# A change to a kernel

A Trainium2 kernel in Tile. Each change is traced through the code before it is run; then its result is given, and at the end why.

## The reference

~~~python
import numpy as np
import jax
import jax.numpy as jnp
def _softmax(x, axis=-1):
    return jax.nn.softmax(x, axis=axis)
def _gelu(x):
    return jax.nn.gelu(x, approximate=True)
def _silu(x):
    return jax.nn.silu(x)
def _sigmoid(x):
    return jax.nn.sigmoid(x)
def _layernorm(x, axis=-1, eps=1e-05):
    m = jnp.mean(x, axis=axis, keepdims=True)
    v = jnp.var(x, axis=axis, keepdims=True)
    return (x - m) / jnp.sqrt(v + eps)
def _scatter_add(tgt, idx, src, axis=0):
    return tgt.at[idx].add(src)
def _segment_sum(src, seg, n):
    return jax.ops.segment_sum(src, seg, n)
kernel_name = 'mk_cond_seq_d1_seqx_r2_a43de0'
def setup_inputs(seed: int=0):
    np.random.seed(seed)
    _w = jnp.asarray
    def _rec_inputs():
        import jax
        import jax.numpy as jnp
        _rk = jax.random.key(seed)
        x = 1.648e-05 + 1 * jax.random.normal(jax.random.fold_in(_rk, 1), (16, 512, 512), jnp.float32)
        _lenS = 512 - jax.random.randint(jax.random.fold_in(_rk, 7), (16,), 0, max(1, 512 // 4) + 1, jnp.int32)
        _lenS2 = 512 - jax.random.randint(jax.random.fold_in(_rk, 8), (16,), 0, max(1, 512 // 4) + 1, jnp.int32)
        cond_1024 = 0.00191187 + 0.999416 * jax.random.normal(jax.random.fold_in(_rk, 11), (16, 512), jnp.float32)
        _validS = jnp.arange(512)[None, :] < _lenS[:, None]
        _validS2 = jnp.arange(512)[None, :] < _lenS2[:, None]
        _causal = jnp.tril(jnp.ones((512, 512), dtype=bool))
        mask_BxSxSx11_ik0 = jnp.where(jnp.ones((16, 512, 512, 11), dtype=bool), 0, 1).astype(jnp.int32)
        return (x, cond_1024, mask_BxSxSx11_ik0)
    x, cond_1024, mask_BxSxSx11_ik0 = _rec_inputs()
    def _L0_cond_setup():
        import jax, jax.numpy as jnp
        import numpy as np
        NONGT = 20
        H = 16
        NEG = -9000000000000000.0
        def _gat_attention(self_feat, cond_adj, label_bias, Wq, bq, Wk, bk, Wout, bout):
            B, N, F = self_feat.shape
            ng = min(NONGT, N)
            dh = F // H
            kv = self_feat[:, :ng]
            qh = (self_feat @ Wq.T + bq).reshape(B, N, H, dh)
            kh = (kv @ Wk.T + bk).reshape(B, ng, H, dh)
            aff = jnp.einsum('bnhd,bmhd->bnhm', qh, kh) * (1.0 / np.sqrt(dh))
            mask = cond_adj[:, :, None, :] > 0
            aff = jnp.where(mask, aff, NEG) + label_bias[:, :, None, :]
            w = jax.nn.softmax(aff, axis=-1)
            out_t = jnp.einsum('bnhm,bmf->bnhf', w, kv)
            out = jnp.einsum('bnhf,hgf->bnhg', out_t, Wout) + bout.reshape(H, F // H)
            return out.reshape(B, N, F)
        def _forward(v, q, adj, W_self, b_self, w_bias, b_bias, Wq, bq, Wk, bk, Wout, bout):
            adj_f = adj.astype(jnp.float32)
            exp_v = v
            row_zero = exp_v.sum(-1) == 0
            q_exp = jnp.where(row_zero[..., None], 0.0, q[:, None, :])
            vcq = jnp.concatenate([exp_v, q_exp], axis=-1)
            self_feat = vcq @ W_self.T + b_self
            output = self_feat
            for d in range(2):
                A = adj_f if d == 0 else jnp.swapaxes(adj_f, 1, 2)
                A = A[:, :, :NONGT, :]
                cond = A.sum(-1)
                vb = A @ w_bias + b_bias
                output = output + _gat_attention(self_feat, cond, vb, Wq[d], bq[d], Wk[d], bk[d], Wout[d], bout[d])
            rel = jax.nn.relu(output)
            return exp_v + rel
        key = jax.random.key(seed)
        ks = jax.random.split(key, 8)
        B, N, L, F, Q = (128, 36, 11, 512, 512)
        IN = F + Q
        s = 0.02
        return {'v': jax.random.normal(ks[0], (B, N, F), jnp.float32), 'q': jax.random.normal(ks[1], (B, Q), jnp.float32), 'adj': jax.random.randint(ks[2], (B, N, N, L), 0, 2, jnp.int32), 'W_self': jax.random.normal(ks[3], (F, IN), jnp.float32) * s, 'b_self': jnp.zeros((F,), jnp.float32), 'w_bias': jax.random.normal(ks[4], (L,), jnp.float32) * s, 'b_bias': jnp.zeros((), jnp.float32), 'Wq': jax.random.normal(ks[5], (2, F, F), jnp.float32) * s, 'bq': jnp.zeros((2, F), jnp.float32), 'Wk': jax.random.normal(ks[6], (2, F, F), jnp.float32) * s, 'bk': jnp.zeros((2, F), jnp.float32), 'Wout': jax.random.normal(ks[7], (2, H, F // H, F), jnp.float32) * s, 'bout': jnp.zeros((2, F), jnp.float32)}
    _L0_cond_all = _L0_cond_setup()
    _L0_cond_in = {k: v for k, v in _L0_cond_all.items() if k in ('W_self', 'b_self', 'w_bias', 'b_bias', 'Wq', 'bq', 'Wk', 'bk', 'Wout', 'bout')}
    del _L0_cond_all
    return {'x': x, 'cond_1024': cond_1024, 'mask_BxSxSx11_ik0': mask_BxSxSx11_ik0, 'L0_cond_W_self': _L0_cond_in['W_self'], 'L0_cond_b_self': _L0_cond_in['b_self'], 'L0_cond_w_bias': _L0_cond_in['w_bias'], 'L0_cond_b_bias': _L0_cond_in['b_bias'], 'L0_cond_Wq': _L0_cond_in['Wq'], 'L0_cond_bq': _L0_cond_in['bq'], 'L0_cond_Wk': _L0_cond_in['Wk'], 'L0_cond_bk': _L0_cond_in['bk'], 'L0_cond_Wout': _L0_cond_in['Wout'], 'L0_cond_bout': _L0_cond_in['bout']}
def reference(x, cond_1024, mask_BxSxSx11_ik0, L0_cond_W_self, L0_cond_b_self, L0_cond_w_bias, L0_cond_b_bias, L0_cond_Wq, L0_cond_bq, L0_cond_Wk, L0_cond_bk, L0_cond_Wout, L0_cond_bout):
    import jax
    import jax.numpy as jnp
    def _L0_cond_ref(v, q, adj, W_self, b_self, w_bias, b_bias, Wq, bq, Wk, bk, Wout, bout):
        import jax, jax.numpy as jnp
        import numpy as np
        NONGT = 20
        H = 16
        NEG = -9000000000000000.0
        def _gat_attention(self_feat, cond_adj, label_bias, Wq, bq, Wk, bk, Wout, bout):
            B, N, F = self_feat.shape
            ng = min(NONGT, N)
            dh = F // H
            kv = self_feat[:, :ng]
            qh = (self_feat @ Wq.T + bq).reshape(B, N, H, dh)
            kh = (kv @ Wk.T + bk).reshape(B, ng, H, dh)
            aff = jnp.einsum('bnhd,bmhd->bnhm', qh, kh) * (1.0 / np.sqrt(dh))
            mask = cond_adj[:, :, None, :] > 0
            aff = jnp.where(mask, aff, NEG) + label_bias[:, :, None, :]
            w = jax.nn.softmax(aff, axis=-1)
            out_t = jnp.einsum('bnhm,bmf->bnhf', w, kv)
            out = jnp.einsum('bnhf,hgf->bnhg', out_t, Wout) + bout.reshape(H, F // H)
            return out.reshape(B, N, F)
        def _forward(v, q, adj, W_self, b_self, w_bias, b_bias, Wq, bq, Wk, bk, Wout, bout):
            adj_f = adj.astype(jnp.float32)
            exp_v = v
            row_zero = exp_v.sum(-1) == 0
            q_exp = jnp.where(row_zero[..., None], 0.0, q[:, None, :])
            vcq = jnp.concatenate([exp_v, q_exp], axis=-1)
            self_feat = vcq @ W_self.T + b_self
            output = self_feat
            for d in range(2):
                A = adj_f if d == 0 else jnp.swapaxes(adj_f, 1, 2)
                A = A[:, :, :NONGT, :]
                cond = A.sum(-1)
                vb = A @ w_bias + b_bias
                output = output + _gat_attention(self_feat, cond, vb, Wq[d], bq[d], Wk[d], bk[d], Wout[d], bout[d])
            rel = jax.nn.relu(output)
            return exp_v + rel
        return _forward(v, q, adj, W_self, b_self, w_bias, b_bias, Wq, bq, Wk, bk, Wout, bout)
    x = _L0_cond_ref(x, cond_1024, mask_BxSxSx11_ik0, L0_cond_W_self, L0_cond_b_self, L0_cond_w_bias, L0_cond_b_bias, L0_cond_Wq, L0_cond_bq, L0_cond_Wk, L0_cond_bk, L0_cond_Wout, L0_cond_bout)
    return x
_drawn_inputs = setup_inputs
def setup_inputs(seed=0):
    import zlib
    import numpy as np
    out = dict(_drawn_inputs(seed))
    spreads = {'L0_cond_b_self': (0.0, 0.1),
     'L0_cond_bq': (0.0, 0.1),
     'L0_cond_bk': (0.0, 0.1),
     'L0_cond_bout': (0.0, 0.1)}
    factors = {}
    for name, (base, spread) in spreads.items():
        noise = np.random.default_rng([zlib.crc32(name.encode()), seed]).standard_normal(out[name].shape)
        drawn = base * np.exp(spread * noise) if base else spread * noise
        out[name] = jnp.asarray(drawn.astype(out[name].dtype))
    for name, factor in factors.items():
        out[name] = (out[name] * factor).astype(out[name].dtype)
    return out
~~~

## The kernel

This version passes the check below.

~~~python
from contextlib import ExitStack
import concourse.bass as bass
import concourse.tile as tile
from concourse import mybir
from concourse._compat import with_exitstack
F32 = mybir.dt.float32
I32 = mybir.dt.int32
AF = mybir.ActivationFunctionType
ALU = mybir.AluOpType
AX = mybir.AxisListType
P = 128
NEG = -9000000000000000.0
@with_exitstack
def gat_kernel(
    ctx: ExitStack,
    tc: tile.TileContext,
    xT,
    xn,
    xkvT,
    qT,
    adj,
    wsT,
    b_self,
    b_row,
    w_bias,
    b_bias,
    wq,
    bq,
    wkT,
    bk,
    woT,
    bout,
    out,
):
    nc = tc.nc
    B, F, N = xT.shape
    NG, L = adj.shape[3], adj.shape[4]
    H, DH = 16, 32
    C = F // P
    HL = P // DH
    NT = N // P
    BM = B * NG
    S = 2 * NG
    W = H * S
    J = W // 32
    SCALE = float(1.0 / DH**0.5)
    PSUM = bass.MemoryType.PSUM
    DRAM = bass.MemoryType.DRAM
    const = ctx.enter_context(tc.tile_pool(name="const", bufs=1))
    dram = ctx.enter_context(tc.tile_pool(name="dram", bufs=1, space=DRAM))
    load = ctx.enter_context(tc.tile_pool(name="load", bufs=2))
    sfp = ctx.enter_context(tc.tile_pool(name="sfp", bufs=3))
    msk = ctx.enter_context(tc.tile_pool(name="msk", bufs=2))
    ps_s = ctx.enter_context(tc.tile_pool(name="ps_s", bufs=2, space=PSUM))
    ps_acc = ctx.enter_context(tc.tile_pool(name="ps_acc", bufs=4, space=PSUM))
    ws_v = const.tile([P, C, F], F32, name="ws_v")
    qw = const.tile([P, C, B], F32, name="qw")
    bo = const.tile([P, C], F32, name="bo")
    wb_sb = const.tile([P, L], F32, name="wb_sb")
    bb_sb = const.tile([P, 1], F32, name="bb_sb")
    g0 = const.tile([P, C, W], F32, name="g0")
    cq_d = dram.tile([B, H, 2, NG], F32, name="cq_d")
    vw_d = dram.tile([2, BM, F], F32, name="vw_d")
    bd_d = dram.tile([B, 32, HL, 2, C, DH], F32, name="bd_d")
    g_d = dram.tile([2 * C, P, B - 2, W // 2], F32, name="g_d")
    g1_d = dram.tile([2 * C, P, W // 2], F32, name="g1_d")
    nz_d = dram.tile([B, N], F32, name="nz_d")
    xs, xns, rss, adjs, nzs, sfs, cqs, gs, vds = {}, {}, {}, {}, {}, {}, {}, {}, {}
    adds, fulls, wts, outs, held, sf_ps, conds, prods = {}, {}, {}, [], [None], {}, {}, {}
    def load_x(b):
        xs[b] = load.tile([P, C, N], F32, tag="x", name=f"x{b}", bufs=4)
        nc.sync.dma_start(xs[b], xT[b].rearrange("(c p) n -> p c n", p=P))
    def load_xn(b, h):
        t = xns[b, h] = load.tile([P, 2, F], F32, tag="xn", name=f"xn{b}_{h}")
        nc.sync.dma_start(t, xn[b].rearrange("(p j) f -> p j f", j=4)[:, 2 * h : 2 * h + 2])
    def load_adj(b, h):
        t = adjs[b, h] = load.tile([P, 2, S * L], I32, tag="adj", name=f"adj{b}_{h}", bufs=3)
        nc.sync.dma_start(
            t, adj[b, h * 2 * P : (h + 1) * 2 * P].rearrange("(t p) d m l -> p t (d m l)", p=P)
        )
    def load_cq(b):
        cqs[b] = load.tile([P, H, S], F32, tag="cq", name=f"cq{b}")
        nc.sync.dma_start(
            cqs[b].rearrange("p h m -> p (h m)"),
            cq_d[b : b + 1].rearrange("b h d m -> b (h d m)").partition_broadcast(P),
        )
    def load_keys(b):
        gs[b] = gp.tile([P, C, W], F32, tag="g", name=f"g{b}")
        src = g1_d if b == 1 else g_d[:, :, b - 2]
        nc.sync.dma_start(gs[b].rearrange("p c (a w) -> p (c a) w", a=2), src.rearrange("x p w -> p x w"))
    def load_values(b):
        vds[b] = gp.tile([P, HL, 2, C, DH], F32, tag="vd", name=f"vd{b}")
        for q in range(4):
            nc.sync.dma_start(vds[b][bass.ts(q, 32)], bd_d[b])
    def blocks():
        vv = vw_d.rearrange("d (b m) (e w) -> d b m e w", m=NG, e=HL)
        bb = bd_d.rearrange("b r e i c g -> b r e i (c g)")
        for e in range(HL):
            for i in range(2):
                j = (e * S) // 32 + i
                for d in range(2):
                    lo = max(e * S + d * NG, 32 * j)
                    hi = min(e * S + (d + 1) * NG, 32 * j + 32)
                    if lo < hi:
                        m, r = lo - e * S - d * NG, lo - 32 * j
                        nc.sync.dma_start(bb[:, r : r + hi - lo, e, i], vv[d, :, m : m + hi - lo, e])
    def row_sum(b, j):
        if j == 0:
            rss[b] = msk.tile([P, 4], F32, tag="rs", name=f"rs{b}")
        t = xns[b, j // 2]
        nc.scalar.activation(t[:, j % 2], t[:, j % 2], AF.Identity, accum_out=rss[b][:, j : j + 1])
    def row_mask(b):
        t = msk.tile([P, 4], F32, tag="nz4", name=f"nz4_{b}")
        nc.vector.tensor_scalar(t, rss[b], 0.0, None, ALU.not_equal)
        nc.sync.dma_start(nz_d[b].rearrange("(p j) -> p j", j=4), t)
    def load_nz(b):
        nzs[b] = load.tile([P, N], F32, tag="nz", name=f"nz{b}")
        nc.sync.dma_start(nzs[b], nz_d[b : b + 1].partition_broadcast(P))
    def self_feat(b, fc, half=None):
        if half != 1:
            if fc == 0:
                sfs[b] = sfp.tile([P, C, N], F32, tag="sf", name=f"sf{b}")
            held[0] = ps_acc.tile([P, 512], F32, tag="acc", name=f"ps_sf{b}_{fc}")
        ps = held[0]
        for k in range(C) if half is None else range(2 * half, 2 * half + 2):
            nc.tensor.matmul(
                ps[:, :N], ws_v[:, k, bass.ts(fc, P)], xs[b][:, k],
                start=(k == 0), stop=(k == C - 1),
            )
        if half != 0:
            sf_ps[b, fc] = ps
    def self_copy(b, fc):
        nc.vector.scalar_tensor_tensor(
            sfs[b][:, fc], nzs[b], qw[:, fc, b : b + 1], sf_ps.pop((b, fc))[:, :N], ALU.mult, ALU.add
        )
    def mask_mul(b, h):
        a = adjs[b, h]
        p = prods[b, h] = msk.tile([P, 2 * S, L], F32, tag="prod", name=f"prod{b}_{h}", bufs=1)
        nc.scalar.copy(p.rearrange("p m l -> p (m l)"), a.rearrange("p t m -> p (t m)"))
        nc.gpsimd.tensor_mul(p, p, wb_sb.unsqueeze(1).to_broadcast([P, 2 * S, L]))
    def mask_count(b, h):
        a = adjs.pop((b, h))
        cond = conds[b, h] = msk.tile([P, 2 * S], F32, tag="cond", name=f"cond{b}_{h}")
        nc.vector.tensor_reduce(cond, a.rearrange("p t (m l) -> p (t m) l", l=L), AX.X, ALU.add)
        nc.vector.tensor_scalar(cond, cond, 0.0, NEG, ALU.is_le, ALU.mult)
    def mask_add(b, h):
        nm = 2 * S
        lb = msk.tile([P, nm], F32, tag="lb", name=f"lb{b}_{h}")
        nc.vector.tensor_reduce(lb, prods.pop((b, h)), AX.X, ALU.add)
        add = msk.tile([P, nm], F32, tag="add", name=f"add{b}_{h}")
        nc.vector.scalar_tensor_tensor(add, conds.pop((b, h)), bb_sb, lb, ALU.add, ALU.add)
        adds[b, h] = add.rearrange("p (t m) -> p t m", t=2)
    def full_add(b, nt):
        f = fulls[b, nt] = msk.tile([P, H * S], F32, tag="full", name=f"full{b}_{nt}").rearrange(
            "p (h m) -> p h m", m=S
        )
        nc.gpsimd.tensor_add(
            f, cqs[b], adds[b, nt // 2][:, nt % 2].unsqueeze(1).to_broadcast([P, H, S])
        )
    def scores(b, nt, a, ps):
        g = gs[b].rearrange("p c (a w) -> p c a w", a=2)
        for k in range(C):
            nc.tensor.matmul(
                ps[:, a, : W // 2], sfs[b][:, k, bass.ts(nt, P)], g[:, k, a],
                start=(k == 0), stop=(k == C - 1),
            )
    full = [P, 2, H, NG]
    def weigh(b, nt, ps):
        pw = ps[:, :, : W // 2]
        p4 = pw.rearrange("p a (h m) -> p a h m", m=NG)
        nc.vector.tensor_add(pw, pw, fulls.pop((b, nt)).rearrange("p (a h) m -> p a (h m)", a=2))
        mx = work.tile([P, 2, H], F32, tag="mx", name=f"mx{b}_{nt}")
        nc.vector.tensor_reduce(mx, p4, AX.X, ALU.max)
        s = work.tile(full, F32, tag="s", name=f"s{b}_{nt}", bufs=3)
        nc.vector.tensor_sub(s, p4, mx.unsqueeze(3).to_broadcast(full))
        return s
    def expo(s):
        sw = s.rearrange("p a h m -> p (a h m)")
        nc.scalar.activation(sw, sw, AF.Exp)
    def normal(b, nt, s):
        sm = work.tile([P, 2, H], F32, tag="sm", name=f"sm{b}_{nt}")
        nc.vector.tensor_reduce(sm, s, AX.X, ALU.add)
        nc.vector.reciprocal(sm, sm)
        nc.gpsimd.tensor_mul(s, s, sm.unsqueeze(3).to_broadcast(full))
    def turn(b, nt, s):
        if nt == 0:
            wts[b] = work.tile([P, NT, W], F32, tag="wt", name=f"wt{b}")
        nc.vector.transpose(wts[b][:, nt], s.rearrange("p a h m -> p (a h m)"))
    def attend(b, cs, banks):
        for n, c in enumerate(cs):
            for i in range(2):
                for e in range(HL):
                    j = c * HL * S // 32 + e * S // 32 + i
                    for q in range(4):
                        r = bass.ts(q, 32)
                        nc.tensor.matmul(
                            banks[q][bass.ts(e, DH), bass.ts(n, P)].rearrange("p (t n) -> p t n", t=NT),
                            vds[b][r, e, i, c], wts[b][r, :, bass.ts(j, 32)],
                            start=(i == 0), stop=(i == 1),
                        )
    def quarter(t, q):
        return t.rearrange("p c (t q n) -> p (c t) q n", t=NT, q=4)[:, :, q]
    def finish(b, o, c0, nch, banks):
        c = slice(c0, c0 + nch)
        for q in range(4):
            nc.vector.tensor_add(
                quarter(o[:, c], q), banks[q][:, : nch * P].rearrange("p (a n) -> p a n", n=32),
                quarter(sfs[b][:, c], q),
            )
        for k in range(c0, c0 + nch):
            nc.scalar.activation(o[:, k], o[:, k], AF.Relu, bias=bo[:, k : k + 1])
    def residual(b, c, o):
        nc.gpsimd.tensor_add(o[:, c], o[:, c], xs[b][:, c])
        outs.append((b, c, o))
    def store():
        for b, c, o in outs:
            nc.sync.dma_start(out[b, bass.ts(c, P)], o[:, c])
        outs.clear()
    with tc.tile_pool(name="setup", bufs=1) as sp:
        wq_sb = sp.tile([P, 2, C, F], F32, name="wq_sb")
        wo_sb = sp.tile([P, 2, C, F], F32, name="wo_sb")
        khT = sp.tile([P, 2 * C, BM], F32, name="khT")
        kvT = sp.tile([P, C, BM], F32, name="kvT")
        q_sb = sp.tile([P, C, B], F32, name="q_sb")
        bs_sb = sp.tile([P, C], F32, name="bs_sb")
        bk_sb = sp.tile([P, 2, C], F32, name="bk_sb")
        bq_sb = sp.tile([P, 2, C], F32, name="bq_sb")
        bo_sb = sp.tile([P, 2, C], F32, name="bo_sb")
        bqw = sp.tile([P, 2, C], F32, name="bqw")
        zero = sp.tile([P, F // 2], F32, name="zero")
        bqbd = sp.tile([P, 2, C, DH], F32, name="bqbd")
        with tc.tile_pool(name="setup_k", bufs=1) as sk, tc.manual_schedule():
            ws_q = sk.tile([P, C, F], F32, name="ws_q")
            wk_sb = sk.tile([P, 2, C, F], F32, name="wk_sb")
            xkv = sk.tile([P, C, BM], F32, name="xkv")
            nzk = sk.tile([P, BM], F32, name="nzk")
            rsk = sk.tile([P, BM], F32, name="rsk")
            ones = sk.tile([P, P], F32, name="ones")
            br_sb = sk.tile([P, F], F32, name="br_sb")
            bqt = sk.tile([P, F], F32, name="bqt")
            for k in range(C):
                nc.sync.dma_start(xkv[:, k], xkvT[k * P : (k + 1) * P])
                nc.sync.dma_start(ws_v[:, k], wsT[k * P : (k + 1) * P])
            nc.sync.dma_start(q_sb, qT.rearrange("(c p) b -> p c b", p=P))
            nc.sync.dma_start(ws_q, wsT[F:].rearrange("(c p) f -> p c f", p=P))
            for sb, src in ((bs_sb, b_self), (bk_sb, bk), (bq_sb, bq), (bo_sb, bout)):
                nc.scalar.dma_start(sb, src)
            nc.scalar.dma_start(wb_sb, w_bias.partition_broadcast(P))
            nc.scalar.dma_start(bb_sb, b_bias.partition_broadcast(P))
            nc.scalar.dma_start(br_sb, b_row.partition_broadcast(P))
            for d in range(2):
                nc.sync.dma_start(wk_sb[:, d], wkT[d].rearrange("(c p) f -> p c f", p=P))
            for d in range(2):
                nc.sync.dma_start(wq_sb[:, d], wq[d].rearrange("(c p) f -> p c f", p=P))
            load_xn(0, 0)
            load_xn(0, 1)
            load_x(0)
            for d in range(2):
                nc.sync.dma_start(wo_sb[:, d], woT[d].rearrange("(c p) f -> p c f", p=P))
            nc.vector.memset(ones, 1.0)
            nc.vector.memset(bqbd, 0.0)
            nc.gpsimd.memset(zero, 0.0)
            for a in range(0, B, 4):
                nc.sync.dma_start(
                    bd_d[a : a + 4].rearrange("b r (e x) i c g -> (b r) e (x i c g)", x=1),
                    zero.unsqueeze(1).to_broadcast([P, HL, F // 2]),
                )
            load_x(1)
            load_adj(0, 0)
            load_adj(0, 1)
            nc.vector.tensor_add(bo, bo_sb[:, 0], bo_sb[:, 1])
            nc.vector.tensor_add(bo, bo, bs_sb)
            nc.gpsimd.tensor_add(rsk, xkv[:, 0], xkv[:, 1])
            for k in range(2, C):
                nc.gpsimd.tensor_add(rsk, rsk, xkv[:, k])
            kv_ps = [ps_acc.tile([P, 512], F32, tag="acc", name=f"ps_kv{fc}") for fc in range(C)]
            for k in range(C):
                for fc in range(C):
                    nc.tensor.matmul(
                        kv_ps[fc][:, :BM], ws_v[:, k, bass.ts(fc, P)], xkv[:, k],
                        start=(k == 0), stop=(k == C - 1),
                    )
            ps = ps_s.tile([P, 2, 512], F32, tag="s", name="ps_nzk")
            nc.tensor.matmul(ps[:, 0, :BM], ones, rsk, start=True, stop=True)
            nc.vector.tensor_scalar(nzk, ps[:, 0, :BM], 0.0, None, ALU.not_equal)
            ps = ps_s.tile([P, 2, 512], F32, tag="s", name="ps_q")
            for fc in range(C):
                for k in range(C):
                    nc.tensor.matmul(
                        ps[:, fc % 2, fc // 2 * B : (fc // 2 + 1) * B], ws_q[:, k, bass.ts(fc, P)],
                        q_sb[:, k], start=(k == 0), stop=(k == C - 1),
                    )
            nc.vector.tensor_copy(
                qw.rearrange("p (i a) b -> p a i b", a=2),
                ps[:, :, : 2 * B].rearrange("p a (i b) -> p a i b", b=B),
            )
            for fc in range(C):
                qp = sk.tile([P, B, NG], F32, tag="qp", name=f"qp{fc}", bufs=2)
                nc.gpsimd.tensor_mul(
                    qp, nzk.rearrange("p (b m) -> p b m", m=NG),
                    qw[:, fc].unsqueeze(2).to_broadcast([P, B, NG]),
                )
                nc.vector.scalar_tensor_tensor(
                    kvT[:, fc], kv_ps[fc][:, :BM], bs_sb[:, fc : fc + 1],
                    qp.rearrange("p b m -> p (b m)"), ALU.add, ALU.add,
                )
            for d in range(2):
                for jc in range(C):
                    ps = ps_acc.tile([P, 512], F32, tag="acc", name=f"ps_k{d}{jc}")
                    for k in range(C):
                        nc.tensor.matmul(
                            ps[:, :BM], wk_sb[:, d, k, bass.ts(jc, P)], kvT[:, k],
                            start=(k == 0), stop=(k == C - 1),
                        )
                    nc.scalar.activation(
                        khT[:, d * C + jc], ps[:, :BM], AF.Identity, bias=bk_sb[:, d, jc : jc + 1],
                    )
                    if d == 1:
                        row_sum(0, jc)
            for d in range(2):
                for c in range(C):
                    nc.vector.scalar_tensor_tensor(
                        bqt, wq_sb[:, d, c], 1.0, br_sb, ALU.mult, ALU.mult,
                        accum_out=bqw[:, d, c : c + 1],
                    )
            nc.vector.tensor_add(bqw, bqw, bq_sb)
            for hl in range(HL):
                nc.vector.tensor_scalar(
                    bqbd[bass.ts(hl, DH), :, :, hl], bqw[bass.ts(hl, DH)], SCALE, None, ALU.mult
                )
            row_mask(0)
            load_nz(0)
            load_xn(1, 0)
            load_xn(1, 1)
        with tc.tile_pool(name="setup_g", bufs=2) as sg, tc.manual_schedule():
            def bias_scores(d):
                ps = ps_acc.tile([P, 512], F32, tag="acc", name=f"ps_c{d}")
                for c in range(C):
                    nc.tensor.matmul(
                        ps[bass.ts(c, DH), :BM], bqbd[:, d, c], khT[:, d * C + c],
                        start=True, stop=True,
                    )
                t = msk.tile([P, H * S], F32, tag="full", name=f"c{d}")[:, :BM]
                nc.scalar.copy(t, ps[:, :BM])
                for c in range(C):
                    nc.scalar.dma_start(
                        cq_d[:, bass.ts(c, HL), d].rearrange("b h m -> h b m"),
                        t[c * DH : c * DH + HL].rearrange("p (b m) -> p b m", m=NG),
                    )
            def values(t, d, half):
                rows = min(P, BM - t * P)
                if half == 0:
                    held[0] = ps_acc.tile([P, 512], F32, tag="acc", name=f"ps_v{t}{d}")
                ps = held[0]
                for k in range(2 * half, 2 * half + 2):
                    nc.tensor.matmul(
                        ps[:rows], kvT[:, k, bass.ds(t * P, rows)], wo_sb[:, d, k],
                        start=(k == 0), stop=(k == C - 1),
                    )
                if half == 1:
                    v = msk.tile([P, H * S], F32, tag="full", name=f"v{t}{d}")[:, :F].rearrange(
                        "p (e c g) -> p e c g", c=C, g=DH
                    )
                    nc.vector.tensor_copy(
                        v[:rows], ps[:rows].rearrange("p (c e g) -> p e c g", c=C, g=DH)
                    )
                    nc.scalar.dma_start(
                        vw_d[d, bass.ds(t * P, rows)], v[:rows].rearrange("p e c g -> p (e c g)")
                    )
            stages = {}
            def keys(fc, d, hg):
                a = hg // 2
                if (fc, a) not in stages:
                    stages[fc, a] = sg.tile([P, B, 2 * HL, 2, NG], F32, tag="st", name=f"st{fc}{a}")
                st = stages[fc, a]
                for half in range(2):
                    ps = ps_s.tile([P, 2, 512], F32, tag="s", name=f"ps_g{fc}{d}{hg}{half}")
                    for i in range(2):
                        r = bass.ts(2 * half + i, DH)
                        nc.tensor.matmul(
                            ps[:, i, :BM], wq_sb[r, d, hg, bass.ts(fc, P)], khT[r, d * C + hg],
                            start=True, stop=True,
                        )
                    to = st[:, :, bass.ds((hg % 2) * HL + 2 * half, 2), d].rearrange("p b h m -> p h b m")
                    of = ps[:, :, :BM].rearrange("p h (b m) -> p h b m", m=NG)
                    if half == 0:
                        nc.scalar.activation(to, of, AF.Copy, scale=SCALE)
                    else:
                        nc.vector.tensor_scalar(to, of, SCALE, None, ALU.mult)
                if d == 1 and hg % 2 == 1:
                    nc.sync.dma_start(
                        g0[:, fc, bass.ts(a, W // 2)], st[:, 0].rearrange("p h d m -> p (h d m)")
                    )
                    nc.sync.dma_start(g1_d[2 * fc + a], st[:, 1].rearrange("p h d m -> p (h d m)"))
                    nc.sync.dma_start(g_d[2 * fc + a], st[:, 2:])
            def self_half(b, fc, half):
                self_feat(b, fc, half)
                if half == 1:
                    self_copy(b, fc)
            other = [(bias_scores, (0,)), (bias_scores, (1,))]
            other += [(self_half, (0, fc, half)) for fc in range(2) for half in range(2)]
            other += [(values, (t, d, half)) for t in range(3) for d in range(2) for half in range(2)]
            other += [(self_half, (0, fc, half)) for fc in range(2, C) for half in range(2)]
            other += [(self_half, (1, fc, half)) for fc in range(C) for half in range(2)]
            order = [(fc, d, 2 * a + i) for fc in range(C) for a in range(2) for d in range(2) for i in range(2)]
            done = 0
            for n, k in enumerate(order):
                keys(*k)
                while done * len(order) < (n + 1) * len(other):
                    f, args = other[done]
                    f(*args)
                    done += 1
                if n == 5:
                    load_cq(0)
                if n == 8:
                    for j in range(4):
                        row_sum(1, j)
                    row_mask(1)
                    load_nz(1)
                if n == 15:
                    load_xn(2, 0)
                    load_xn(2, 1)
                    load_x(2)
                if n == 22:
                    mask_mul(0, 0)
                    mask_count(0, 0)
                    blocks()
                if n == 26:
                    mask_add(0, 0)
                    full_add(0, 0)
    gp = ctx.enter_context(tc.tile_pool(name="gp", bufs=2))
    work = ctx.enter_context(tc.tile_pool(name="work", bufs=2))
    gs[0] = g0
    SF_SLOTS = {0: (0,), 2: (1, 2), 3: (3,)}
    with tc.manual_schedule():
        load_keys(1)
        load_values(0)
        prev = None
        o = None
        banks = None
        for b in range(B):
            def ahead(nt):
                return SF_SLOTS.get(nt, ()) if 0 < b < B - 1 else ()
            for nt in range(NT):
                store()
                if nt == 0:
                    if b > 0 and b + 1 < B:
                        load_keys(b + 1)
                    if b > 0 and b + 2 < B:
                        load_xn(b + 2, 0)
                        load_xn(b + 2, 1)
                if nt == 1 and b + 1 < B:
                    load_adj(b + 1, 0)
                    load_cq(b + 1)
                    if b > 0 and b + 2 < B:
                        load_x(b + 2)
                if nt == 3 and b + 1 < B:
                    load_values(b + 1)
                    load_adj(b + 1, 1)
                if prev is not None:
                    normal(*prev)
                ps = ps_s.tile([P, 2, 512], F32, tag="s", name=f"ps_s{b}_{nt}")
                if nt == 3:
                    for fc in ahead(2)[1:]:
                        self_copy(b + 1, fc)
                    for fc in ahead(3):
                        self_feat(b + 1, fc)
                if nt == 1 and b > 0:
                    banks = [ps_acc.tile([P, 512], F32, tag="acc", name=f"ps_o{b - 1}_{q}") for q in range(4)]
                for a in range(2):
                    if nt in (1, 2) and b > 0:
                        c = 2 * nt - 2 + a
                        attend(b - 1, (c,), [t[:, c * P :] for t in banks])
                    if nt == 2 and a == 1 and b > 0:
                        o = work.tile([P, C, N], F32, tag="o", name=f"o{b - 1}")
                        finish(b - 1, o, 0, C, banks)
                    scores(b, nt, a, ps)
                if nt == 0:
                    mask_mul(b, 1)
                    mask_count(b, 1)
                if nt == 1:
                    mask_add(b, 1)
                if nt == 2 and b + 1 < B:
                    mask_mul(b + 1, 0)
                    mask_count(b + 1, 0)
                if nt == 3 and b + 1 < B:
                    mask_add(b + 1, 0)
                if prev is not None:
                    turn(*prev)
                if nt == 3:
                    for fc in ahead(3):
                        self_copy(b + 1, fc)
                    if b + 2 < B:
                        row_mask(b + 2)
                s = weigh(b, nt, ps)
                expo(s)
                if nt < NT - 1:
                    full_add(b, nt + 1)
                elif b + 1 < B:
                    full_add(b + 1, 0)
                if nt >= 2 and b > 0:
                    residual(b - 1, 2 * nt - 4, o)
                    residual(b - 1, 2 * nt - 3, o)
                if nt != 3:
                    for fc in ahead(nt):
                        self_feat(b + 1, fc)
                    for fc in ahead(nt)[:1]:
                        self_copy(b + 1, fc)
                if b + 2 < B:
                    if 0 < nt < 3:
                        row_sum(b + 2, 2 * nt - 2)
                        row_sum(b + 2, 2 * nt - 1)
                    if nt == 3:
                        load_nz(b + 2)
                prev = (b, nt, s)
        store()
        b = B - 1
        normal(*prev)
        turn(*prev)
        o = work.tile([P, C, N], F32, tag="o", name=f"o{b}")
        first = [ps_acc.tile([P, 512], F32, tag="acc", name=f"ps_o{b}_{q}") for q in range(4)]
        pairs = [ps_s.tile([P, 2, 512], F32, tag="s", name=f"ps_o{b}_{q}_2") for q in range(2)]
        second = [pairs[q // 2][:, q % 2] for q in range(4)]
        for c0, banks in ((0, first), (2, second)):
            attend(b, (c0, c0 + 1), banks)
            finish(b, o, c0, 2, banks)
        for c in range(C):
            if c < 2:
                residual(b, c, o)
            else:
                nc.vector.tensor_add(o[:, c], o[:, c], xs[b][:, c])
                outs.append((b, c, o))
            store()
def kernel(**inputs):
    import numpy as np
    import concourse.bacc as bacc
    from concourse.bass_utils import run_bass_kernel_spmd
    given = {k: np.asarray(v) for k, v in inputs.items()}
    x = given["x"]
    mask = given["mask_BxSxSx11_ik0"]
    w = {k[len("L0_cond_"):]: v for k, v in given.items() if k.startswith("L0_cond_")}
    B, N, F = x.shape
    NG = 20
    def chunked(a):
        return np.moveaxis(a.reshape(*a.shape[:-1], F // P, P), -1, 0)
    host = {
        "xT": x.transpose(0, 2, 1),
        "xn": x,
        "xkvT": x[:, :NG].reshape(B * NG, F).T,
        "qT": given["cond_1024"].T,
        "adj": np.stack([mask[:, :, :NG], mask[:, :NG].transpose(0, 2, 1, 3)], axis=2),
        "wsT": w["W_self"].T,
        "b_self": chunked(w["b_self"]),
        "b_row": w["b_self"].reshape(1, -1),
        "w_bias": w["w_bias"].reshape(1, -1),
        "b_bias": w["b_bias"].reshape(1, 1),
        "wq": w["Wq"],
        "bq": chunked(w["bq"]),
        "wkT": w["Wk"].transpose(0, 2, 1),
        "bk": chunked(w["bk"]),
        "woT": w["Wout"].reshape(2, F, F).transpose(0, 2, 1),
        "bout": chunked(w["bout"]),
    }
    nc = bacc.Bacc("TRN2", target_bir_lowering=False, num_devices=1)
    arrays, args = {}, []
    for name, a in host.items():
        a = np.ascontiguousarray(a)
        arrays[f"in_{name}"] = a
        args.append(nc.dram_tensor(f"in_{name}", a.shape, mybir.dt.from_np(a.dtype), kind="ExternalInput").ap())
    args.append(nc.dram_tensor("out_T", (B, F, N), F32, kind="ExternalOutput").ap())
    with tile.TileContext(nc) as tc:
        gat_kernel(tc, *args)
    r = run_bass_kernel_spmd(nc, [arrays], core_ids=[0])
    return np.ascontiguousarray(np.asarray(r.results[0]["out_T"]).transpose(0, 2, 1))
~~~

## The check

Each version is built for the chip and then run in the instruction-level simulator with its race detector on. The run must end, and the outputs must be finite and agree with the reference within bounds. A version can fail by a data race, a semaphore race, a deadlock, NaN or inf, wrong values, a read of memory that it has not written, or a refusal by the build. The simulator fills memory that was never written with NaN and refuses most reads of bytes that still belong to an earlier tile. Tile gives a tile its slot at its first write; tiles of one tag take their slots in the order in which the code first writes them, while other ready work may be reordered; a deadlock over slots is found when the kernel is built.

## Change 1, to the kernel above

~~~diff
--- before.py
+++ after.py
@@ -109,13 +109,13 @@
             rss[b] = msk.tile([P, 4], F32, tag="rs", name=f"rs{b}")
         t = xns[b, j // 2]
         nc.scalar.activation(t[:, j % 2], t[:, j % 2], AF.Identity, accum_out=rss[b][:, j : j + 1])
-    def row_mask(b):
+    def row_mask(b, queue=nc.sync):
         t = msk.tile([P, 4], F32, tag="nz4", name=f"nz4_{b}")
         nc.vector.tensor_scalar(t, rss[b], 0.0, None, ALU.not_equal)
-        nc.sync.dma_start(nz_d[b].rearrange("(p j) -> p j", j=4), t)
-    def load_nz(b):
+        queue.dma_start(nz_d[b].rearrange("(p j) -> p j", j=4), t)
+    def load_nz(b, queue=nc.sync):
         nzs[b] = load.tile([P, N], F32, tag="nz", name=f"nz{b}")
-        nc.sync.dma_start(nzs[b], nz_d[b : b + 1].partition_broadcast(P))
+        queue.dma_start(nzs[b], nz_d[b : b + 1].partition_broadcast(P))
     def self_feat(b, fc, half=None):
         if half != 1:
             if fc == 0:
@@ -169,16 +169,16 @@
         pw = ps[:, :, : W // 2]
         p4 = pw.rearrange("p a (h m) -> p a h m", m=NG)
         nc.vector.tensor_add(pw, pw, fulls.pop((b, nt)).rearrange("p (a h) m -> p a (h m)", a=2))
-        mx = work.tile([P, 2, H], F32, tag="mx", name=f"mx{b}_{nt}")
+        mx = soft.tile([P, 2, H], F32, tag="mx", name=f"mx{b}_{nt}")
         nc.vector.tensor_reduce(mx, p4, AX.X, ALU.max)
-        s = work.tile(full, F32, tag="s", name=f"s{b}_{nt}", bufs=3)
+        s = soft.tile(full, F32, tag="s", name=f"s{b}_{nt}", bufs=3)
         nc.vector.tensor_sub(s, p4, mx.unsqueeze(3).to_broadcast(full))
         return s
     def expo(s):
         sw = s.rearrange("p a h m -> p (a h m)")
         nc.scalar.activation(sw, sw, AF.Exp)
     def normal(b, nt, s):
-        sm = work.tile([P, 2, H], F32, tag="sm", name=f"sm{b}_{nt}")
+        sm = soft.tile([P, 2, H], F32, tag="sm", name=f"sm{b}_{nt}")
         nc.vector.tensor_reduce(sm, s, AX.X, ALU.add)
         nc.vector.reciprocal(sm, sm)
         nc.gpsimd.tensor_mul(s, s, sm.unsqueeze(3).to_broadcast(full))
@@ -260,11 +260,6 @@
             nc.vector.memset(ones, 1.0)
             nc.vector.memset(bqbd, 0.0)
             nc.gpsimd.memset(zero, 0.0)
-            for a in range(0, B, 4):
-                nc.sync.dma_start(
-                    bd_d[a : a + 4].rearrange("b r (e x) i c g -> (b r) e (x i c g)", x=1),
-                    zero.unsqueeze(1).to_broadcast([P, HL, F // 2]),
-                )
             load_x(1)
             load_adj(0, 0)
             load_adj(0, 1)
@@ -328,8 +323,8 @@
                 nc.vector.tensor_scalar(
                     bqbd[bass.ts(hl, DH), :, :, hl], bqw[bass.ts(hl, DH)], SCALE, None, ALU.mult
                 )
-            row_mask(0)
-            load_nz(0)
+            row_mask(0, nc.scalar)
+            load_nz(0, nc.scalar)
             load_xn(1, 0)
             load_xn(1, 1)
         with tc.tile_pool(name="setup_g", bufs=2) as sg, tc.manual_schedule():
@@ -401,7 +396,6 @@
             other += [(self_half, (0, fc, half)) for fc in range(2) for half in range(2)]
             other += [(values, (t, d, half)) for t in range(3) for d in range(2) for half in range(2)]
             other += [(self_half, (0, fc, half)) for fc in range(2, C) for half in range(2)]
-            other += [(self_half, (1, fc, half)) for fc in range(C) for half in range(2)]
             order = [(fc, d, 2 * a + i) for fc in range(C) for a in range(2) for d in range(2) for i in range(2)]
             done = 0
             for n, k in enumerate(order):
@@ -415,8 +409,14 @@
                 if n == 8:
                     for j in range(4):
                         row_sum(1, j)
-                    row_mask(1)
-                    load_nz(1)
+                    row_mask(1, nc.scalar)
+                    load_nz(1, nc.scalar)
+                if n == 10:
+                    for a in range(0, B, 4):
+                        nc.sync.dma_start(
+                            bd_d[a : a + 4].rearrange("b r (e x) i c g -> (b r) e (x i c g)", x=1),
+                            zero.unsqueeze(1).to_broadcast([P, HL, F // 2]),
+                        )
                 if n == 15:
                     load_xn(2, 0)
                     load_xn(2, 1)
@@ -424,10 +424,11 @@
                 if n == 22:
                     mask_mul(0, 0)
                     mask_count(0, 0)
+                if n == 27:
                     blocks()
-                if n == 26:
                     mask_add(0, 0)
                     full_add(0, 0)
+    soft = ctx.enter_context(tc.tile_pool(name="soft", bufs=2))
     gp = ctx.enter_context(tc.tile_pool(name="gp", bufs=2))
     work = ctx.enter_context(tc.tile_pool(name="work", bufs=2))
     gs[0] = g0
@@ -440,7 +441,7 @@
         banks = None
         for b in range(B):
             def ahead(nt):
-                return SF_SLOTS.get(nt, ()) if 0 < b < B - 1 else ()
+                return SF_SLOTS.get(nt, ()) if b + 1 < B else ()
             for nt in range(NT):
                 store()
                 if nt == 0:
@@ -467,6 +468,9 @@
                         self_feat(b + 1, fc)
                 if nt == 1 and b > 0:
                     banks = [ps_acc.tile([P, 512], F32, tag="acc", name=f"ps_o{b - 1}_{q}") for q in range(4)]
+                if nt == 0:
+                    for fc in ahead(0):
+                        self_feat(b + 1, fc)
                 for a in range(2):
                     if nt in (1, 2) and b > 0:
                         c = 2 * nt - 2 + a
@@ -487,11 +491,11 @@
                     mask_add(b + 1, 0)
                 if prev is not None:
                     turn(*prev)
-                if nt == 3:
-                    for fc in ahead(3):
+                if nt in (0, 3):
+                    for fc in ahead(nt):
                         self_copy(b + 1, fc)
-                    if b + 2 < B:
-                        row_mask(b + 2)
+                if nt == 3 and b + 2 < B:
+                    row_mask(b + 2)
                 s = weigh(b, nt, ps)
                 expo(s)
                 if nt < NT - 1:
@@ -501,7 +505,7 @@
                 if nt >= 2 and b > 0:
                     residual(b - 1, 2 * nt - 4, o)
                     residual(b - 1, 2 * nt - 3, o)
-                if nt != 3:
+                if nt == 2:
                     for fc in ahead(nt):
                         self_feat(b + 1, fc)
                     for fc in ahead(nt)[:1]:
~~~

### Trace

1. The hunks in order.
- `row_mask` and `load_nz` gain `queue=nc.sync`; this touches `nz_d` and the tags `nz4` and `nz`.
- `mx`, `s` and `sm` move from pool `work` to pool `soft`.
- The zero fill of `bd_d` leaves the first setup block.
- `row_mask(0)` and `load_nz(0)` go to `nc.scalar`.
- The eight `self_half` entries for b=1 leave `other`.
- `row_mask(1)` and `load_nz(1)` go to `nc.scalar`, and the zero fill arrives at n == 10.
- `blocks()`, `mask_add(0, 0)` and `full_add(0, 0)` go to n == 27.
- `soft` opens before `gp`.
- `ahead` now covers b = 0.
- Slot 0 of `self_feat` moves in front of `scores`, and its `self_copy` goes after `turn`.

2. New queue arguments. `nc = tc.nc` stands above both definitions, so the defaults resolve. Existing lines such as `nc.scalar.dma_start(wb_sb, w_bias.partition_broadcast(P))` use the same kind of source and queue. The Trainium skill's DMA page says a DMA issued from ACT is hardware-generated like one from SP; there is no cast or accumulate here, so the operands are legal.

3. Is the read of `nz_d` ordered behind its write? Both DMAs sit on the ACT queue, and the skill says two DMAs on one queue are not ordered by the queue. However, `nz_d` is a tile of pool `dram`, and the write to row b precedes the read of row b in program order. Tile therefore puts a completion wait between them. Row 0 and row 1 are distinct.

4. Can ACT block for ever on those DMAs? For b=0, ACT waits for the DVE `tensor_scalar` of `rss[0]`. DVE reaches it after the `bqt`, `bqw` and `bqbd` work, which needs loaded weights, `bq_sb` and `br_sb`. `rss[0]` comes from `row_sum(0, jc)`, earlier on ACT. For b=1 at n=8, DVE must first finish its evacuations up to n=8, which wait on PE, which waits for `ps_s` slots freed by ACT activations issued earlier. Every wait points backwards, so no cycle forms.

5. `other` now has 2 + 4 + 12 + 4 = 22 entries, with 32 trips. The loop leaves `done` at the ceiling of (n+1)·22/32.
- n=0: 1.
- n=5: ceil(4.125) = 5, so both `bias_scores` entries precede `load_cq(0)`.
- n=22: ceil(15.81) = 16.
- n=26: ceil(18.56) = 19.
- n=27: ceil(19.25) = 20.
- n=31: 22, everything done.

6. The `values` entries hold indices 6 to 17, so 18 must be done before `blocks()` reads `vw_d`. At n=22 only 16 would be; at n=27 there are 20. The move of `blocks()` is thus needed, and it suffices. BM = 320 gives t = 0, 1, 2 with 128, 128 and 64 rows, all written by then.

7. Does the zero fill still precede `blocks()`? It is issued at n=10 and `blocks()` at n=27. Both write `bd_d`, a tracked tile, so the overlap is ordered by a completion wait. `zero` belongs to `sp`, which stays open around `setup_g`, and `nc.gpsimd.memset(zero, 0.0)` remains in the first block. `load_values(0)` reads `bd_d` afterwards. All 16 batches are covered by a = 0, 4, 8, 12.

8. SP queue in the second block: the zero DMAs need only the memset. `load_xn(2, ...)` at n=15 needs `row_sum(1, j)` from n=8. The `st` DMAs of trip 27 are issued before `blocks()`. `blocks()` waits for ACT-issued `vw_d` stores whose work was issued by trip 26 or earlier. A later `st` tile waits on SP DMAs already in line ahead. No cycle.

9. Tag `full`, two slots: c0, c1, six `v` tiles, then `full0_0`. At n=27 all `v` tiles are already written, so first-write order equals code order. `prod` has one slot: `prod0_0` is read by `mask_add(0, 0)` at n=27, before `mask_mul(0, 1)` in the main loop. `cond` has two slots and one live tile here.

10. Are `soft` names bound in time? `weigh` and `normal` are called only in the main block, after `soft = ctx.enter_context(...)`. Tags and buffer counts are kept: mx 2, s 3, sm 2. The same bytes leave `work`, so the main-phase total is unchanged apart from placement. `soft` now overlays freed setup memory; the releases of those tiles order the first writes. The remaining setup matmuls do not depend on main-block work.

11. Who now produces `sfs[1]`? In b=0, `ahead(nt)` is nonempty for nt 0, 2 and 3 because 1 < 16. At nt=0 `self_feat(1, 0)` creates `sf1`, then `self_copy(1, 0)` follows. At nt=2 chunks 1 and 2 are multiplied and chunk 1 copied. At nt=3 chunk 2 is copied, chunk 3 multiplied before `scores`, and copied after `turn`. All four columns are written before `scores(1, 0)`. The inputs `xs[1]`, `nzs[1]` and `qw` come from setup.

12. Middle trip, b=5. Slot 0 writes `sf6` chunk 0, and `if nt in (0, 3)` copies it once; `if nt == 2` keeps the other path from repeating it. `sf_ps.pop` thus finds each key exactly once. Last trip, b=15: `ahead` returns `()`, and `sfs[15]` was made in b=14.

13. Tag `acc`, four banks. At b=5, nt=0 the prior four users are among earlier `ps_o` and sf tiles, all with their readers issued. At nt=1 four `ps_o4` tiles are taken; the sf tile of slot 0 has its `self_copy` on DVE in nt=0, ahead of nt=1 work. `finish` at nt=2 reads the four before `self_feat(6, 1)` asks for a bank. PE never waits for a DVE instruction that itself waits on later PE work.

14. Does moving `self_feat` in front of `scores(b, 0)` make a cycle? Its bank is free from nt=3 or earlier. DVE then runs `normal`, `mask_count`, `turn`, `self_copy` and `weigh`; of the PE work, the copy needs only what is already ahead of `scores`. PSUM totals 2·2 + 4 = 8 banks, as before, and `acc` and `s` tiles occupy different banks.

15. Other rotations. `nz2` is loaded at the end of b=0 into the slot of `nz0`, last read by `self_copy(0, 3)` in setup; `nz1` is last read earlier in nt=3. `sf` has three slots: in b=2, `sf3` takes the slot of `sf0`, last read by `finish` in b=1, nt=2. `x` has four slots: `x4` in b=2, nt=1 follows the residuals of b=0 in b=1, nt=3.

16. Weighing: no fault was found. The riskiest new access is `blocks()` reading `vw_d` and writing over the later zero fill. It is closed by the count 20 ≥ 18 at n == 27 and by the fill at `if n == 10`. The forecast is a pass.

Verdict before the run: it passes the check (chance of passing: 91 in 100).

### Result

The version passed the check. It also gave the right result on a Trainium2 chip.

## Why change 1 passed

A near version produced NaN or inf:

~~~text
NonfiniteError: vw_d_82 has 4608 nan elements, 18.75%
~~~

From that version to this one:

~~~diff
--- before.py
+++ after.py
@@ -425,6 +425,6 @@
                     mask_mul(0, 0)
                     mask_count(0, 0)
+                if n == 27:
                     blocks()
-                if n == 26:
                     mask_add(0, 0)
                     full_add(0, 0)
~~~

The place most likely to break is `blocks()` reading `vw_d`, because its last writers are `values` calls that a counter spreads over the trips. With the eight `self_half` entries gone, `other` holds 22 entries; `values` takes indices 6 to 17. The `while` line leaves 16 done at n = 22, so indices 16 and 17, both halves of `values` for t = 2, d = 1, are still to come. At n = 27, 20 are done, and `if n == 27:` above `blocks()` keeps the read behind all writers.

The near version calls `blocks()` at n = 22. Its first copy with d = 1 (e = 0, i = 0) takes rows 0 to 11 of 16 batches, 128 wide: 24576 elements. The unwritten rows 256 to 319 cover batches 13 to 15 in that range: 3 × 12 × 128 = 4608, which is 18.75% and matches the message exactly.

The deciding rule comes from the code's order: a dependency is drawn to earlier writes, so a write traced later does not hold the read back. The NaN fill of unwritten memory is the check's stated rule. In the kernel before the change, 30 entries gave 22 done at n = 22, which protected the same call.

The trace in hindsight. The forecast was right. Step 6 decided it: indices 6 to 17, 18 entries needed, 16 at n = 22 and 20 at n = 27, so the move of `blocks()` is needed and sufficient. The near run confirms the shortfall exactly where step 6 placed it. Step 5's counts of 1, 5, 16, 19, 20 and 22 recompute. The pass also settles, for the simulator and this one chip run, the doubts on queue order in steps 3 and 4, the slot rotations in steps 9, 13 and 15, and the `soft` pool in step 10.

To carry over. When entries are removed from a list that a counter spreads over loop trips, recount how many entries are done at each fixed trip where another call reads their output, and check that the last writer is among them.
